# A change to a kernel

A Trainium2 kernel in raw Bass. Each change is traced through the code before it is run; then its result is given, and at the end why.

## The inputs

From the reference program:

~~~python
kernel_name = 'mk_seq_preln_d2_jaxref_r8_b5bab5'
~~~

The reference program's inputs, by name, type and shape:

~~~text
L0_attn_seq: float32 [2, 1024, 128]
L0_attn_ln_g: float32 [128]
L0_attn_ln_b: float32 [128]
L0_attn_in_proj_w: float32 [512, 128]
L0_attn_conv_w: float32 [256, 4]
L0_attn_conv_b: float32 [256]
L0_attn_x_proj_w: float32 [40, 256]
L0_attn_dt_proj_w: float32 [256, 8]
L0_attn_dt_proj_b: float32 [256]
L0_attn_A_log: float32 [256, 16]
L0_attn_D: float32 [256]
L0_attn_out_proj_w: float32 [128, 256]
L0_attn_res_scale: float32 []
L0_ffn_gate_W: float32 [128, 8]
L0_ffn_gate_b: float32 [8]
L0_ffn_W1: float32 [8, 128, 256]
L0_ffn_b1: float32 [8, 256]
L0_ffn_W2: float32 [8, 256, 128]
L0_ffn_b2: float32 [8, 128]
L0_ffn_ln_gamma: float32 [128]
L0_ffn_ln_beta: float32 [128]
L1_attn_Wq: float32 [6, 128, 128]
L1_attn_Wk: float32 [6, 128, 128]
L1_attn_bq: float32 [6, 128]
L1_attn_bk: float32 [6, 128]
L1_attn_ln1_w: float32 [6, 128]
L1_attn_ln1_b: float32 [6, 128]
L1_attn_ln2_w: float32 [6, 128]
L1_attn_ln2_b: float32 [6, 128]
L1_attn_ln3_w: float32 [6, 128]
L1_attn_ln3_b: float32 [6, 128]
L1_attn_W1: float32 [6, 512, 128]
L1_attn_b1: float32 [6, 512]
L1_attn_W2: float32 [6, 128, 512]
L1_attn_b2: float32 [6, 128]
L1_ffn_w_gate: float32 [352, 128]
L1_ffn_w_up: float32 [352, 128]
L1_ffn_w_down: float32 [128, 352]
~~~

## The kernel

This version passes the check below. Parts that the changes do not touch are left out, as marked.

~~~python
from contextlib import ExitStack
import concourse.bass as bass
from concourse import mybir
F32 = mybir.dt.float32
BF16 = mybir.dt.bfloat16
ALU = mybir.AluOpType
ACT = mybir.ActivationFunctionType
AX = mybir.AxisListType
T, D, NT = 2048, 128, 16
B, L, RT = 2, 1024, 8
NL, NHEAD, DH = 6, 16, 8
SPLIT = 9 * DH
EPS = 1e-5
ISD = float(1.0 / (8.0 ** 0.5))
WCOLS = 256 + 512 + 512 + 7 * 128 + 6
MIDS = [(2.5, 2.0), (1.75, 1.0), (1.25, 1.0), (0.75, 1.0), (0.25, 1.0)]
class Stream:
    def __init__(self, sems, name):
        self.sems, self.name, self.ops, self.seen = sems, name, [], {}
    def wait(self, *marks):
        for m in marks:
            if m is not None and self.seen.get(m[0], 0) < m[1]:
                self.seen[m[0]] = m[1]
                sem, v = self.sems.get(m[0]), m[1]
                self.ops.append([lambda e, sem=sem, v=v: e.wait_ge(sem, v), None, 0])
    def do(self, fn):
        self.ops.append([fn, None, 0])
    def sig(self, fn, name, by=1):
        sem = self.sems.get(name)
        mark = self.sems.bump(name, by)
        self.ops.append([lambda e: fn(e).then_inc(sem, by), name, 1])
        self.last = mark
        return mark
    def link(self, fn):
        m = self.sig(fn, self.name + "_chain")
        self.wait(m)
        return m
    def play(self, e):
        for op in self.ops:
            op[0](e)
class Sems:
    def __init__(self, nc, ctx):
        self.nc, self.ctx, self.made, self.count = nc, ctx, {}, {}
    def get(self, name):
        if name not in self.made:
            self.made[name] = self.ctx.enter_context(self.nc.semaphore("s_" + name))
            self.count[name] = 0
        return self.made[name]
    def bump(self, name, by):
        self.count[name] += by
        return (name, self.count[name])
POOLW = 224
LAG, LAGP = 2, 3
def build(nc, io):
    ctx = ExitStack()
    with ctx:
        sems = Sems(nc, ctx)
        PE, ACTE, DVE, POOL, SP = (Stream(sems, n) for n in ("pe", "act", "dve", "pool", "sp"))
        streams = (PE, ACTE, DVE, POOL, SP)
        def sbuf(c, name, shape, dt=F32):
            return c.enter_context(nc.sbuf_tensor(name, shape, dt))
        bank = [ctx.enter_context(nc.psum_tensor(f"bank{i}", [128, 1024], F32)) for i in range(4)]
        def pb(i):
            return bank[i // 2][:, (i % 2) * 512:(i % 2) * 512 + 512]
        def load(dst, src, name, *after):
            SP.wait(*after)
            return SP.sig(lambda e: e.dma_start(dst, src), name, 16)
        def fence(*dmas):
            marks = list(dmas)
            for s in (ACTE, DVE, POOL, PE):
                if s is PE:
                    PE.wait(*marks)
                marks.append(s.sig(FENCE[s.name], "fence_" + s.name))
            for s in streams:
                s.wait(*marks)
        X = sbuf(ctx, "X", [128, NT, D])
        ident = sbuf(ctx, "ident", [128, 128])
# ... lines 78 to 81 left out
        m_x = load(X[:, :, :], io["x"].rearrange("(n p) d -> p n d", p=128), "ld_x")
        m_id = load(ident[:, :], io["ident"], "ld_id")
        m_cst = load(cst[:, :], io["cst"], "ld_cst")
        FENCE = {
# ... lines 86 to 96 left out
        CO = io["cols"]
        def c_(name, a=0, n=None):
            o, w = CO[name]
            n = w if n is None else n
            return cst[:, o + a:o + a + n]
        def layernorm(src, dst, n, c, tag, after):
            st = sbuf(c, tag + "_st", [128, n, 6])
            mv = sbuf(c, tag + "_mv", [128, n, 2])
            va = sbuf(c, tag + "_va", [128, n])
            rs = sbuf(c, tag + "_rs", [128, n])
            nb = sbuf(c, tag + "_nb", [128, n])
            out, rstd = [None] * n, {}
            def stats(q):
                w = slice(4 * q, 4 * q + 4)
                for i in range(4 * q, 4 * q + 4):
                    DVE.wait(*(after[i] if isinstance(after, dict) else after))
                    m = DVE.sig(lambda e, i=i: nc.vector.bn_stats(st[:, i, :], src[:, i, :]), "bn")
                DVE.wait(m)
                for i in range(4 * q, 4 * q + 4):
                    m = DVE.sig(lambda e, i=i: nc.vector.bn_aggr(mv[:, i, :], st[:, i, :]), "bn")
                DVE.wait(m)
                v = DVE.sig(lambda e: nc.vector.tensor_scalar(va[:, w], mv[:, w, 1], EPS, None, ALU.add), "ln_var")
                POOL.wait(v)
                rstd[q] = POOL.sig(lambda e: nc.gpsimd.tensor_tensor(rs[:, w], va[:, w], mhalf[:, 0:4], ALU.pow), "ln_rstd")
            def apply(q):
                w = slice(4 * q, 4 * q + 4)
                DVE.wait(rstd[q])
                m = DVE.sig(lambda e: nc.vector.scalar_tensor_tensor(nb[:, w], mv[:, w, 0], -1.0, rs[:, w], ALU.mult, ALU.mult), "ln_nb")
                ACTE.wait(m)
                for i in range(4 * q, 4 * q + 4):
                    if i % 2 == 0:
                        out[i] = DVE.sig(lambda e, i=i: nc.vector.tensor_scalar(
                            dst[:, i, :], src[:, i, :], mv[:, i, 0:1], rs[:, i:i + 1], ALU.subtract, ALU.mult), "ln_out")
                    else:
                        out[i] = ACTE.sig(lambda e, i=i: nc.scalar.activation(
                            dst[:, i, :], src[:, i, :], ACT.Identity, bias=nb[:, i:i + 1], scale=rs[:, i:i + 1]), "ln_out_act")
            for q in range(n // 4 + 1):
                if q < n // 4:
                    stats(q)
                if q:
                    apply(q - 1)
            DVE.wait(out[-1], out[-2])
            return out
        def transpose_all(src, done, banks, evac):
            outs = []
            for j in range(4):
                k = banks[j % len(banks)]
                if j >= len(banks):
                    PE.wait(outs[j - len(banks)])
                for t in range(4):
                    i = 4 * j + t
                    PE.wait(done[i])
                    f = lambda e, i=i, k=k, t=t: nc.tensor.transpose(pb(k)[:, t * 128:t * 128 + 128], src[:, i, :], ident[:, :])
                    m = PE.sig(f, "tr") if t == 3 else PE.do(f)
                outs.append(evac(j, pb(k), m))
            return outs
        pa = ExitStack()
        Z = sbuf(pa, "Z", [128, 2, T])
        SQ = sbuf(pa, "SQ", [128, NT, D])
        XS = sbuf(pa, "XS", [128, 2, T])
        DT = sbuf(pa, "DT", [128, 2, T])
        U = sbuf(pa, "U", [128, 2, T])
        BC3 = sbuf(pa, "BC3", [96, T], BF16)
        Aneg = sbuf(pa, "Aneg", [128, 32])
        sel = sbuf(pa, "sel", [96, 32, 128], BF16)
        pa2 = ExitStack()
        XT = sbuf(pa2, "XT", [128, T])
        XI = sbuf(pa2, "XI", [128, 2, 2, 3 + L])
        wa = sbuf(pa2, "wa", [128, io["wa"].shape[1]])
        T1 = sbuf(pa2, "T1", [128, T])
        T2 = sbuf(pa2, "T2", [128, T])
        XN = T1[:, :].rearrange("p (n d) -> p n d", n=NT)
        m_wa = load(wa[:, :], io["wa"], "ld_wa")
        DVE.wait(m_cst, m_wa)
        ACTE.wait(m_cst)
        PE.wait(m_wa)
        WAO = io["wa_cols"]
        def w_(name, a=0, n=None):
            o, w = WAO[name]
            n = w if n is None else n
            return wa[:, o + a:o + a + n]
        m_sq = layernorm(X, SQ, NT, pa2, "ln0", [m_x])
        m_xn = layernorm(SQ, XN, NT, pa2, "ln1", {i: [m] for i, m in enumerate(m_sq)})
        def evac_xt(j, p, m):
            DVE.wait(m)
            return DVE.sig(lambda e: nc.vector.tensor_scalar(XT[:, j * 512:j * 512 + 512], p, c_("ln_g"), c_("ln_b"),
                                                             ALU.mult, ALU.add), "xt")
        m_xt = transpose_all(XN, m_xn, [0, 1], evac_xt)
        m_pad = DVE.sig(lambda e: nc.vector.memset(XI[:, :, :, 0:3], 0.0), "pad")
        m_A = ACTE.sig(lambda e: nc.scalar.activation(Aneg[:, :], c_("A_log"), ACT.Exp), "Aexp")
        DVE.wait(m_A)
        m_A = DVE.sig(lambda e: nc.vector.tensor_scalar(Aneg[:, :], Aneg[:, :], -1.0, None, ALU.mult), "Aneg")
        m_sel = DVE.sig(lambda e: nc.vector.tensor_copy(
            sel[:, :, :], w_("e3")[0:96, :].unsqueeze(2).to_broadcast([96, 32, 128])), "sel")
        free = {}
        m_in = {}
        n = 0
        for j in range(4):
            PE.wait(m_xt[j])
            for ec in range(4):
                k = 2 + n % 4
                n += 1
                PE.wait(free.get(k))
                m = PE.sig(lambda e, j=j, ec=ec, k=k: nc.tensor.matmul(
                    pb(k), w_("in_proj", ec * 128, 128), XT[:, j * 512:j * 512 + 512], start=True, stop=True), "inproj")
                ACTE.wait(m)
                if ec < 2:
                    b, o = j // 2, 3 + (j % 2) * 512
                    dst = XI[:, ec, b, o:o + 512]
                else:
                    dst = Z[:, ec - 2, j * 512:j * 512 + 512]
                free[k] = m_in[ec, j] = ACTE.sig(lambda e, dst=dst, k=k: nc.scalar.activation(dst, pb(k), ACT.Copy), "inproj_out")
        DVE.wait(m_pad)
        m_xs = {}
        for c in range(2):
            for b in range(2):
                acc = XS[:, c, b * L:b * L + L]
                DVE.wait(m_in[c, 2 * b + 1])
                cw = c_("conv_w")[:, c * 4:c * 4 + 4]
                DVE.link(lambda e, c=c, b=b, acc=acc, cw=cw: nc.vector.tensor_scalar(
                    acc, XI[:, c, b, 0:L], cw[:, 0:1], c_("conv_b", c, 1), ALU.mult, ALU.add))
                for k in range(1, 4):
                    m = DVE.link(lambda e, c=c, b=b, acc=acc, cw=cw, k=k: nc.vector.scalar_tensor_tensor(
                        acc, XI[:, c, b, k:k + L], cw[:, k:k + 1], acc, ALU.mult, ALU.add))
                m_xs[c, b] = m
        def silu_gate(x, t1, m, mult_into, tag):
            ACTE.wait(m)
            me = ACTE.sig(lambda e: nc.scalar.activation(t1, x, ACT.Exp, scale=-1.0), tag)
            DVE.wait(me)
            DVE.link(lambda e: nc.vector.tensor_scalar(t1, t1, 1.0, None, ALU.add))
            DVE.link(lambda e: nc.vector.reciprocal(t1, t1))
            return DVE.link(lambda e: nc.vector.tensor_tensor(mult_into, x, t1, ALU.mult))
        m_silu = {}
        for c in range(2):
            for b in range(2):
                s = slice(b * L, b * L + L)
                tt = (T1 if c == 0 else T2)[:, s]
                ACTE.wait(m_xt[-1])
                m_silu[c, b] = silu_gate(XS[:, c, s], tt, m_xs[c, b], XS[:, c, s], "xsilu")
        m_bc = []
        m_dr = []
        DR = XT
        for j in range(4):
            b = j // 2
            PE.wait(m_silu[0, b], m_silu[1, b], free.get(2 + j), m_in[3, 3])
            for c in range(2):
                f = lambda e, c=c, j=j: nc.tensor.matmul(pb(2 + j)[0:96, :], w_("xp_bc", c * 96, 96),
                                                         XS[:, c, j * 512:j * 512 + 512], start=(c == 0), stop=(c == 1))
                m = PE.sig(f, "xproj") if c else PE.do(f)
            m_bc.append(m)
        for j in range(4):
            PE.wait(m_xt[3], m_dr[j - 2] if j >= 2 else None)
            for c in range(2):
                f = lambda e, c=c, j=j: nc.tensor.matmul(pb(j % 2)[0:8, :], w_("xp_dt", c * 8, 8),
                                                         XS[:, c, j * 512:j * 512 + 512], start=(c == 0), stop=(c == 1))
                m = PE.sig(f, "xproj_dt") if c else PE.do(f)
            ACTE.wait(m)
            m_dr.append(ACTE.sig(lambda e, j=j: nc.scalar.activation(DR[0:8, j * 512:j * 512 + 512], pb(j % 2)[0:8, :], ACT.Copy), "dr"))
        HB = sbuf(pa2, "HB", [96, T], BF16)
        MB = sbuf(pa2, "MB", [96, T], BF16)
        for j in range(4):
            s = slice(j * 512, j * 512 + 512)
            p = pb(2 + j)
            DVE.wait(m_bc[j])
            DVE.link(lambda e, p=p, s=s: nc.vector.tensor_copy(HB[:, s], p[0:96, :]))
            DVE.do(lambda e, s=s: nc.vector.tensor_copy(BC3[0:32, s], HB[0:32, s]))
            DVE.link(lambda e, p=p, s=s: nc.vector.tensor_tensor(T1[0:96, s], p[0:96, :], HB[:, s], ALU.subtract))
            m_bc[j] = DVE.link(lambda e, s=s: nc.vector.tensor_copy(MB[:, s], T1[0:96, s]))
            DVE.do(lambda e, s=s: nc.vector.tensor_copy(BC3[32:64, s], MB[32:64, s]))
            m_bc3 = DVE.link(lambda e, s=s: nc.vector.tensor_tensor(BC3[64:96, s], T1[64:96, s], MB[64:96, s], ALU.subtract))
        for c in range(2):
            for j in range(4):
                s = slice(j * 512, j * 512 + 512)
                k = 2 + (4 * c + j) % 4
                PE.wait(m_bc3, m_dr[j], free.get(k))
                m = PE.sig(lambda e, c=c, s=s, k=k: nc.tensor.matmul(pb(k), w_("dtw", c * 128, 128)[0:8, :], DR[0:8, s],
                                                                     start=True, stop=True), "dtproj")
                DVE.wait(m)
                free[k] = DVE.link(lambda e, c=c, s=s, k=k: nc.vector.tensor_scalar(DT[:, c, s], pb(k), c_("dt_b", c, 1), None, ALU.add))
        m_u = None
        for c in range(2):
            v, q, t1, t2 = DT[:, c, :], U[:, c, :], T1[:, :], T2[:, :]
            ACTE.wait(free[2], free[3], free[4], free[5], m_u)
            m = ACTE.sig(lambda e, v=v: nc.scalar.activation(T1[:, :], v, ACT.Abs), "sp_abs")
            ACTE.wait(m)
            m = ACTE.sig(lambda e: nc.scalar.activation(T1[:, :], T1[:, :], ACT.Exp, scale=-1.0), "sp_exp")
            DVE.wait(m)
            m = DVE.link(lambda e: nc.vector.tensor_scalar(T2[:, :], T1[:, :], 1.0, None, ALU.add))
            DVE.link(lambda e: nc.vector.scalar_tensor_tensor(T1[:, :], T2[:, :], 1.0, T1[:, :], ALU.subtract, ALU.subtract))
            ACTE.wait(m)
            m = ACTE.sig(lambda e, q=q: nc.scalar.activation(q, T2[:, :], ACT.Ln), "sp_ln")
            DVE.wait(m)
            DVE.link(lambda e: nc.vector.reciprocal(T2[:, :], T2[:, :]))
            DVE.link(lambda e: nc.vector.tensor_tensor(T1[:, :], T1[:, :], T2[:, :], ALU.mult))
            DVE.link(lambda e, q=q: nc.vector.tensor_tensor(T1[:, :], q, T1[:, :], ALU.subtract))
            DVE.link(lambda e, v=v: nc.vector.scalar_tensor_tensor(v, v, 0.0, T1[:, :], ALU.max, ALU.add))
            m_u = DVE.link(lambda e, c=c, v=v, q=q: nc.vector.tensor_tensor(q, v, XS[:, c, :], ALU.mult))
        fence(m_sel)
        pa2.close()
        ps = ExitStack()
        NB = 4
        dA = sbuf(ps, "dA", [128, NB, L])
        dB = sbuf(ps, "dB", [128, NB, L])
        hs = sbuf(ps, "hs", [128, 2, L])
        hC = sbuf(ps, "hC", [128, NB, L])
        Bs = sbuf(ps, "Bs", [128, 2, L])
        ow = sbuf(ps, "ow", [128, 2, 128])
        m_ow = load(ow[:, :, :], io["ow"].rearrange("p (c d) -> p c d", c=2), "ld_ow")
        C2 = [bank[2], bank[3]]
        m_scan, m_mulC, m_y, m_da, m_db, m_bs = {}, {}, {}, {}, {}, {}
        u = 0
        prev_c = None
        m_y2 = {}
        for b in range(2):
            for s in range(16):
                g = b * 16 + s
                sl = lambda half, b=b: slice(b * L + half * 512, b * L + half * 512 + 512)
                PE.wait(m_bs.get(g - 1))
                for half in range(2):
                    f = lambda e, s=s, half=half, sl=sl: nc.tensor.matmul(
                        bank[2][:, half * 512:half * 512 + 512], sel[:, s, :], BC3[:, sl(half)], start=True, stop=True)
                    m = PE.sig(f, "bcast_b") if half else PE.do(f)
                ACTE.wait(m, m_db.get((g - 2, 1)))
                m_bs[g] = ACTE.sig(lambda e, g=g: nc.scalar.activation(Bs[:, g % 2, :], bank[2][:, :], ACT.Copy), "b_rows")
                PE.wait(m_mulC.get((g - 1, 1)))
                for half in range(2):
                    f = lambda e, s=s, half=half, sl=sl: nc.tensor.matmul(
                        bank[3][:, half * 512:half * 512 + 512], sel[:, 16 + s, :], BC3[:, sl(half)], start=True, stop=True)
                    mc = PE.sig(f, "bcast_c") if half else PE.do(f)
                for c in range(2):
                    k = (2 * g + c) % NB
                    pk = divmod(2 * g + c - NB, 2)
                    tok = slice(b * L, b * L + L)
                    ACTE.wait(m_scan.get(pk))
                    m_da[g, c] = ACTE.sig(lambda e, c=c, s=s, k=k, tok=tok: nc.scalar.activation(
                        dA[:, k, :], DT[:, c, tok], ACT.Exp, scale=Aneg[:, c * 16 + s:c * 16 + s + 1]), "decay")
                    POOL.wait(m_bs[g], m_scan.get(pk))
                    m_db[g, c] = POOL.sig(lambda e, c=c, g=g, k=k, tok=tok: nc.gpsimd.tensor_tensor(
                        dB[:, k, :], U[:, c, tok], Bs[:, g % 2, :], ALU.mult), "drive")
                    DVE.wait(m_da[g, c], m_db[g, c])
                    m_scan[g, c] = DVE.sig(lambda e, k=k, c=c: nc.vector.tensor_tensor_scan(
                        hs[:, c, :], dA[:, k, :], dB[:, k, :], 0.0, ALU.mult, ALU.add), "scan")
                    DVE.wait(m_scan[g, c], mc, m_y.get(pk))
                    m_mulC[g, c] = DVE.sig(lambda e, k=k, c=c: nc.vector.tensor_tensor(
                        hC[:, k, :], bank[3][:, :], hs[:, c, :], ALU.mult), "mulC")
                def ysum(g, c):
                    PE.wait(m_mulC[g, c])
                    k = (2 * g + c) % NB
                    if g % 16 == 0:
                        PE.wait(m_y2.get((g // 16 - 1, c)))
                    for half in range(2):
                        f = lambda e, c=c, k=k, half=half, g=g: nc.tensor.matmul(
                            bank[c][:, half * 512:half * 512 + 512], ident[:, :], hC[:, k, half * 512:half * 512 + 512],
                            start=(g % 16 == 0), stop=(g % 16 == 15))
                        m = PE.sig(f, "ysum") if half else PE.do(f)
                    m_y[g, c] = m
                for c in range(2):
                    if prev_c is not None:
                        ysum(prev_c, c)
                prev_c = g
                if s == 15:
                    for c in range(2):
                        ysum(g, c)
                    prev_c = None
                    for c in range(2):
                        tok = slice(b * L, b * L + L)
                        DVE.wait(m_y[g, c])
                        m_y2[b, c] = DVE.link(lambda e, c=c, tok=tok: nc.vector.scalar_tensor_tensor(
                            XS[:, c, tok], XS[:, c, tok], c_("D", c, 1), bank[c][:, :], ALU.mult, ALU.add))
        for b in range(2):
            tok = slice(b * L, b * L + L)
            for c in range(2):
                z = Z[:, c, tok]
                m = silu_gate(z, dA[:, 2 * (b % 2) + c, :], m_scan[31, 1], z, "zsilu")
                m_yz = DVE.link(lambda e, c=c, tok=tok, z=z: nc.vector.tensor_tensor(XS[:, c, tok], XS[:, c, tok], z, ALU.mult))
            for i in range(8 * b, 8 * b + 8):
                k = 4 + (i // 4) % 2
                if i % 4 == 0:
                    PE.wait(m_yz, m_ow, m_mulC[31, 1], m_bs[31], free.get(k))
                for c in range(2):
                    f = lambda e, i=i, c=c, k=k: nc.tensor.matmul(
                        pb(k)[:, (i % 4) * 128:(i % 4) * 128 + 128], XS[:, c, i * 128:i * 128 + 128], ow[:, c, :],
                        start=(c == 0), stop=(c == 1))
                    m = PE.sig(f, "outproj") if c else PE.do(f)
                if i % 4 == 3:
                    j = i - 3
                    DVE.link(lambda e, j=j: nc.vector.tensor_tensor(X[:, j:j + 4, :], X[:, j:j + 4, :], SQ[:, j:j + 4, :], ALU.add))
                    DVE.wait(m)
                    free[k] = DVE.link(lambda e, j=j, k=k: nc.vector.scalar_tensor_tensor(
                        X[:, j:j + 4, :], pb(k).rearrange("p (n d) -> p n d", n=4), c_("res"), X[:, j:j + 4, :], ALU.mult, ALU.add))
        fence()
        ps.close()
        pa.close()
        free = {}
# ... lines 391 to 400 left out
        m_mb = load(mb[:, :], io["moe_bc"], "ld_mb")
        PE.wait(("ld_w1", 16), m_w, m_gw, m_b2e)
        DVE.wait(m_mb)
        POOL.wait(m_mb)
        R = sbuf(pm, "R", [128, NT, D])
        RTr = sbuf(pm, "RTr", [128, T])
        m_r = layernorm(X, R, NT, pm, "ln2", [])
        def evac_plain(dst, name):
            def evac(j, p, m):
                ACTE.wait(m)
                return ACTE.sig(lambda e: nc.scalar.activation(dst[:, j * 512:j * 512 + 512], p, ACT.Copy), name)
            return evac
# ... lines 413 to 418 left out
        OH = [sbuf(pm, "OH0", [128, NT, 8]), sbuf(pm, "OH1", [128, NT, 8])]
        VT = sbuf(pm, "VT", [128, 2, NT])
        kk = sbuf(pm, "kk", [128, NT])
        def bc8(a):
            return a.unsqueeze(2).to_broadcast([128, NT, 8])
        def rep(a):
            return a.unsqueeze(1).to_broadcast([128, NT, 8])
        gate_b, order8 = mb[:, 0:8], c_("order8")
        DVE.wait(m)
        V = nc.vector
# ... lines 429 to 446 left out
        EO = [sbuf(pm, "EO0", [128, NT, D]), sbuf(pm, "EO1", [128, NT, D])]
        OT = sbuf(pm, "OT", [8, T])
        HS = sbuf(pm, "HS", [128, 3, 2, 512])
        BO = sbuf(pm, "BO", [128, NT, D])
        BT = sbuf(pm, "BT", [128, T])
# ... lines 452 to 522 left out
        free = {}
        pt = ExitStack()
        CP, CG = 512, 1024 - POOLW
        rel = sbuf(pt, "rel", [128, 1920])
        WL = sbuf(pt, "WL", [128, 2, WCOLS])
        H = sbuf(pt, "H", [128, 2, 2, RT, 129])
        QS = sbuf(pt, "QS", [128, 3, NHEAD, 512], BF16)
        KS = sbuf(pt, "KS", [128, 2, NHEAD, L], BF16)
        NE = 4
        E = sbuf(pt, "E", [128, NE, L])
        acc = sbuf(pt, "acc", [128, 2, L])
        ET = sbuf(pt, "ET", [128, L])
        PQ = sbuf(pt, "PQ", [128, 6, 512], BF16)
        QF = sbuf(pt, "QF", [128, 2, 2, 128])
# ... lines 537 to 544 left out
        NM, ZS, RZ = sm[:, 0:4], sm[:, 4:12], sm[:, 12:20]
# ... lines 546 to 552 left out
        G = nc.gpsimd
# ... lines 554 to 561 left out
        def wl(l, name, a, n):
            return WL[:, l % 2, wo[name] + a:wo[name] + a + n]
# ... lines 564 to 727 left out
        def advance():
            for x in list(bg):
                try:
                    next(x)
                except StopIteration:
                    bg.remove(x)
# ... lines 734 to 740 left out
        N = len(heads)
# ... lines 742 to 763 left out
        def recip(g):
            DVE.wait(m_ex[g], m_dg.get(g - 8), m_wg.get(g - 8))
            m_rz[g] = DVE.sig(lambda e: V.reciprocal(RZ[:, g % 8:g % 8 + 1], ZS[:, g % 8:g % 8 + 1]), "rz")
# ... lines 767 to 813 left out
        I_, NBL = 352, 22
        XN = sbuf(pf, "XF", [128, NT, D])
        XQ = sbuf(pf, "XQ", [128, NT, D])
        XQT = sbuf(pf, "XQT", [128, T])
# ... lines 818 to 825 left out
        QA = sbuf(pf, "QA", [128, 2, T])
        QP = sbuf(pf, "QP", [128, 2, T])
        QC = sbuf(pf, "QC", [128, 2, 2, 128])
# ... lines 829 to 851 left out
        m1 = quant(wg[:, :, :].rearrange("p n d -> p (n d)"), wq[:, :, :].rearrange("p n d -> p (n d)"), 768, [m_fw])
# ... lines 853 to 875 left out
        GT = 2
        HH = sbuf(pf, "HH", [128, 2, GT, I_])
        HQ = sbuf(pf, "HQ", [128, 2, GT, I_])
        ee = sbuf(pf, "ee", [128, 2, I_])
        HT = sbuf(pf, "HT", [128, 2, 3, 128])
# ... lines 881 to 918 left out
        NG = NT // GT
# ... lines 920 to 941 left out
def kernel(**inputs):
# ... lines 943 to 956 left out
    def per_chan(a):
        return a.reshape(-1, 128).T
    def rows(a):
        return np.broadcast_to(a.reshape(1, -1), (128, a.size))
# ... lines 961 to 972 left out
    e3 = np.zeros((96, 32), f32)
    e3[np.arange(96), np.arange(96) % 32] = 1.0
    wa, wa_cols = cols([
        ("in_proj", g[p + "in_proj_w"].T),
        ("xp_bc", np.concatenate([bc, bc, bc], axis=2).transpose(1, 0, 2).reshape(128, 192)),
        ("xp_dt", xp[:, :, 0:8].transpose(1, 0, 2).reshape(128, 16)),
        ("dtw", g[p + "dt_proj_w"].T), ("e3", e3),
    ])
# ... lines 981 to 1001 left out
    io = {k: nc.dram_tensor("in_" + k, v.shape, F32, kind="ExternalInput").ap() for k, v in arrays.items()}
    io["cols"], io["wa_cols"] = cst_cols, wa_cols
    io["scratch"] = nc.dram_tensor("scratch", (2, 2, 6, 128, 512), BF16, kind="Internal").ap()
    io["out"] = nc.dram_tensor("out_0", (2048, 128), F32, kind="ExternalOutput").ap()
# ... lines 1006 to 1009 left out
~~~

## The check

Each version is built for the chip and then run in the instruction-level simulator with its race detector on. The run must end, and the outputs must be finite and agree with the reference within bounds. A version can fail by a data race, a semaphore race, a deadlock, NaN or inf, wrong values, a read of memory that it has not written, or a refusal by the build. The simulator fills memory that was never written with NaN and refuses most reads of bytes that still belong to an earlier tile. The race detector takes semaphore waits and drains, with what follows from them, as order. Queue order serves between TensorE's matmuls and transposes, except in the row-tile case below; on another engine it does not order a compute instruction's write after an earlier compute instruction's read, whatever the distance. It also counts as data races, when nothing orders them, two engines on one PSUM bank and 32-partition quadrant, reads included; two matmuls from different row tiles of one tiling mode into one bank and quadrant; and two Pool instructions in which different Q7 cores both read or both write the same 16 partitions, the cores being counted from each operand's start partition. A wait on an engine's compute instruction covers its earlier compute instructions. Most reads of SBUF or PSUM bytes last written under another tensor's name are refused, padding included.

## Change 1, to the kernel above

~~~diff
--- before.py
+++ after.py
@@ -152,240 +152,269 @@
             return outs
         pa = ExitStack()
         Z = sbuf(pa, "Z", [128, 2, T])
-        SQ = sbuf(pa, "SQ", [128, NT, D])
         XS = sbuf(pa, "XS", [128, 2, T])
         DT = sbuf(pa, "DT", [128, 2, T])
         U = sbuf(pa, "U", [128, 2, T])
         BC3 = sbuf(pa, "BC3", [96, T], BF16)
         Aneg = sbuf(pa, "Aneg", [128, 32])
         sel = sbuf(pa, "sel", [96, 32, 128], BF16)
-        pa2 = ExitStack()
-        XT = sbuf(pa2, "XT", [128, T])
-        XI = sbuf(pa2, "XI", [128, 2, 2, 3 + L])
-        wa = sbuf(pa2, "wa", [128, io["wa"].shape[1]])
-        T1 = sbuf(pa2, "T1", [128, T])
-        T2 = sbuf(pa2, "T2", [128, T])
-        XN = T1[:, :].rearrange("p (n d) -> p n d", n=NT)
+        wa = sbuf(pa, "wa", [128, io["wa"].shape[1]])
+        ow = sbuf(pa, "ow", [128, 2, 128])
+        SQ = sbuf(pa, "SQ", [128, RT, D])
+        XI = sbuf(pa, "XI", [128, 2, 3 + L])
+        T1 = sbuf(pa, "T1", [128, 2, L])
+        T2 = sbuf(pa, "T2", [128, 2, L])
+        MB = sbuf(pa, "MB", [96, 512], BF16)
+        NB = 3
+        dA = sbuf(pa, "dA", [128, NB, L])
+        dB = sbuf(pa, "dB", [128, NB, L])
+        hC = sbuf(pa, "hC", [128, NB, L])
+        hs = sbuf(pa, "hs", [128, 2, L])
+        Bs = sbuf(pa, "Bs", [128, 2, L])
+        Cs = sbuf(pa, "Cs", [128, 2, L])
+        XN = T1[:, 0, :].rearrange("p (n d) -> p n d", n=RT)
+        XT = T2[:, 0, :]
+        DR = XI[0:8, 0, 0:L]
+        V, A_, G = nc.vector, nc.scalar, nc.gpsimd
         m_wa = load(wa[:, :], io["wa"], "ld_wa")
-        DVE.wait(m_cst, m_wa)
-        ACTE.wait(m_cst)
-        PE.wait(m_wa)
+        m_ow = load(ow[:, :, :], io["ow"].rearrange("p (c d) -> p c d", c=2), "ld_ow")
         WAO = io["wa_cols"]
         def w_(name, a=0, n=None):
             o, w = WAO[name]
             n = w if n is None else n
             return wa[:, o + a:o + a + n]
-        m_sq = layernorm(X, SQ, NT, pa2, "ln0", [m_x])
-        m_xn = layernorm(SQ, XN, NT, pa2, "ln1", {i: [m] for i, m in enumerate(m_sq)})
-        def evac_xt(j, p, m):
-            DVE.wait(m)
-            return DVE.sig(lambda e: nc.vector.tensor_scalar(XT[:, j * 512:j * 512 + 512], p, c_("ln_g"), c_("ln_b"),
-                                                             ALU.mult, ALU.add), "xt")
-        m_xt = transpose_all(XN, m_xn, [0, 1], evac_xt)
-        m_pad = DVE.sig(lambda e: nc.vector.memset(XI[:, :, :, 0:3], 0.0), "pad")
-        m_A = ACTE.sig(lambda e: nc.scalar.activation(Aneg[:, :], c_("A_log"), ACT.Exp), "Aexp")
-        DVE.wait(m_A)
-        m_A = DVE.sig(lambda e: nc.vector.tensor_scalar(Aneg[:, :], Aneg[:, :], -1.0, None, ALU.mult), "Aneg")
-        m_sel = DVE.sig(lambda e: nc.vector.tensor_copy(
-            sel[:, :, :], w_("e3")[0:96, :].unsqueeze(2).to_broadcast([96, 32, 128])), "sel")
-        free = {}
-        m_in = {}
-        n = 0
-        for j in range(4):
-            PE.wait(m_xt[j])
+        m_bank = {}
+        m_ready, m_out0 = {}, {}
+        def prelude(b, banks, m_x, before):
+            T0 = b * L
+            turn = [0]
+            def take():
+                k = banks[turn[0] % len(banks)]
+                turn[0] += 1
+                PE.wait(m_bank.get(k))
+                return k
+            for s in (PE, ACTE, DVE, POOL):
+                s.wait(*before)
+            Xb = X[:, b * RT:b * RT + RT, :]
+            m_sq = layernorm(Xb, SQ, RT, pa, f"ln0{b}", m_x)
+            yield
+            m_xn = layernorm(SQ, XN, RT, pa, f"ln1{b}", {i: [m] for i, m in enumerate(m_sq)})
+            yield
+            ACTE.wait(m_cst)
+            m_xt = []
+            for j in range(2):
+                k = take()
+                for t in range(4):
+                    PE.wait(m_xn[4 * j + t])
+                    f = lambda e, j=j, t=t, k=k: nc.tensor.transpose(pb(k)[:, t * 128:t * 128 + 128], XN[:, 4 * j + t, :], ident[:, :])
+                    m = PE.sig(f, "tr") if t == 3 else PE.do(f)
+                ACTE.wait(m)
+                m_bank[k] = ACTE.sig(lambda e, j=j, k=k: A_.activation(XT[:, j * 512:j * 512 + 512], pb(k), ACT.Identity,
+                                                                      bias=c_("ln_b"), scale=c_("ln_g")), "xt")
+                m_xt.append(m_bank[k])
+            POOL.wait(*m_xn[-2:])
+            m_out0[b] = POOL.sig(lambda e: G.tensor_tensor(Xb, Xb, SQ[:, :, :], ALU.add), "seq_res")
+            yield
+            m_pad = DVE.sig(lambda e: V.memset(XI[:, :, 0:3], 0.0), "pad")
+            PE.wait(m_wa)
+            m_xi = {}
             for ec in range(4):
-                k = 2 + n % 4
-                n += 1
-                PE.wait(free.get(k))
-                m = PE.sig(lambda e, j=j, ec=ec, k=k: nc.tensor.matmul(
-                    pb(k), w_("in_proj", ec * 128, 128), XT[:, j * 512:j * 512 + 512], start=True, stop=True), "inproj")
+                for j in range(2):
+                    k = take()
+                    PE.wait(m_xt[j])
+                    m = PE.sig(lambda e, j=j, ec=ec, k=k: nc.tensor.matmul(
+                        pb(k), w_("in_proj", ec * 128, 128), XT[:, j * 512:j * 512 + 512], start=True, stop=True), "inproj")
+                    m_lastin = m
+                    ACTE.wait(m, m_pad)
+                    if ec < 2:
+                        f = lambda e, ec=ec, j=j, k=k: A_.activation(XI[:, ec, 3 + j * 512:3 + j * 512 + 512], pb(k), ACT.Copy)
+                    else:
+                        f = lambda e, ec=ec, j=j, k=k: A_.activation(Z[:, ec - 2, T0 + j * 512:T0 + j * 512 + 512], pb(k), ACT.Silu)
+                    m_bank[k] = ACTE.sig(f, "inproj_out")
+                if ec < 2:
+                    m_xi[ec] = m_bank[k]
+                yield
+            tok = slice(T0, T0 + L)
+            DVE.wait(m_pad, m_cst)
+            m_cv = []
+            for c in range(2):
+                acc = XS[:, c, tok]
+                DVE.wait(m_xi[c])
+                cw = c_("conv_w")[:, c * 4:c * 4 + 4]
+                DVE.link(lambda e, c=c, acc=acc, cw=cw: V.tensor_scalar(
+                    acc, XI[:, c, 0:L], cw[:, 0:1], c_("conv_b", c, 1), ALU.mult, ALU.add))
+                for k in range(1, 4):
+                    m = DVE.link(lambda e, c=c, acc=acc, cw=cw, k=k: V.scalar_tensor_tensor(
+                        acc, XI[:, c, k:k + L], cw[:, k:k + 1], acc, ALU.mult, ALU.add))
+                m_cv.append(m)
+                if b:
+                    yield
+            for c in range(2):
+                ACTE.wait(m_cv[c])
+                m_xs = ACTE.sig(lambda e, c=c: A_.activation(XS[:, c, tok], XS[:, c, tok], ACT.Silu), "xsilu")
+            yield
+            PE.wait(m_xs)
+            for j in range(2):
+                k = take()
+                s = slice(T0 + j * 512, T0 + j * 512 + 512)
+                for c in range(2):
+                    f = lambda e, c=c, k=k, s=s: nc.tensor.matmul(pb(k)[0:96, :], w_("xp_bc", c * 96, 96), XS[:, c, s], start=(c == 0), stop=(c == 1))
+                    m = PE.sig(f, "xproj") if c else PE.do(f)
+                t1 = T1[0:96, 1, j * 512:j * 512 + 512]
                 ACTE.wait(m)
-                if ec < 2:
-                    b, o = j // 2, 3 + (j % 2) * 512
-                    dst = XI[:, ec, b, o:o + 512]
-                else:
-                    dst = Z[:, ec - 2, j * 512:j * 512 + 512]
-                free[k] = m_in[ec, j] = ACTE.sig(lambda e, dst=dst, k=k: nc.scalar.activation(dst, pb(k), ACT.Copy), "inproj_out")
-        DVE.wait(m_pad)
-        m_xs = {}
-        for c in range(2):
-            for b in range(2):
-                acc = XS[:, c, b * L:b * L + L]
-                DVE.wait(m_in[c, 2 * b + 1])
-                cw = c_("conv_w")[:, c * 4:c * 4 + 4]
-                DVE.link(lambda e, c=c, b=b, acc=acc, cw=cw: nc.vector.tensor_scalar(
-                    acc, XI[:, c, b, 0:L], cw[:, 0:1], c_("conv_b", c, 1), ALU.mult, ALU.add))
-                for k in range(1, 4):
-                    m = DVE.link(lambda e, c=c, b=b, acc=acc, cw=cw, k=k: nc.vector.scalar_tensor_tensor(
-                        acc, XI[:, c, b, k:k + L], cw[:, k:k + 1], acc, ALU.mult, ALU.add))
-                m_xs[c, b] = m
-        def silu_gate(x, t1, m, mult_into, tag):
-            ACTE.wait(m)
-            me = ACTE.sig(lambda e: nc.scalar.activation(t1, x, ACT.Exp, scale=-1.0), tag)
-            DVE.wait(me)
-            DVE.link(lambda e: nc.vector.tensor_scalar(t1, t1, 1.0, None, ALU.add))
-            DVE.link(lambda e: nc.vector.reciprocal(t1, t1))
-            return DVE.link(lambda e: nc.vector.tensor_tensor(mult_into, x, t1, ALU.mult))
-        m_silu = {}
-        for c in range(2):
-            for b in range(2):
-                s = slice(b * L, b * L + L)
-                tt = (T1 if c == 0 else T2)[:, s]
-                ACTE.wait(m_xt[-1])
-                m_silu[c, b] = silu_gate(XS[:, c, s], tt, m_xs[c, b], XS[:, c, s], "xsilu")
-        m_bc = []
-        m_dr = []
-        DR = XT
-        for j in range(4):
-            b = j // 2
-            PE.wait(m_silu[0, b], m_silu[1, b], free.get(2 + j), m_in[3, 3])
+                m = ACTE.sig(lambda e, k=k, s=s: A_.activation(BC3[:, s], pb(k)[0:96, :], ACT.Copy), "bc_hi")
+                DVE.wait(m)
+                m = m_bank[k] = DVE.sig(lambda e, k=k, s=s, t1=t1: V.tensor_tensor(t1, pb(k)[0:96, :], BC3[:, s], ALU.subtract), "bc_rest")
+                ACTE.wait(m, m_mb[0])
+                m = ACTE.sig(lambda e, t1=t1: A_.activation(MB[:, :], t1, ACT.Copy), "bc_mid")
+                DVE.wait(m)
+                DVE.do(lambda e, s=s: V.tensor_copy(BC3[32:64, s], MB[32:64, :]))
+                m_bc = m_mb[0] = DVE.sig(lambda e, s=s, j=j: V.tensor_tensor(
+                    BC3[64:96, s], T1[64:96, 1, j * 512:j * 512 + 512], MB[64:96, :], ALU.subtract), "bc_low")
+                k = take()
+                for c in range(2):
+                    f = lambda e, c=c, k=k, s=s: nc.tensor.matmul(pb(k)[0:8, :], w_("xp_dt", c * 8, 8), XS[:, c, s], start=(c == 0), stop=(c == 1))
+                    m = PE.sig(f, "xproj_dt") if c else PE.do(f)
+                ACTE.wait(m, m_cv[1])
+                m_dr = m_bank[k] = ACTE.sig(lambda e, j=j, k=k: A_.activation(DR[:, j * 512:j * 512 + 512], pb(k)[0:8, :], ACT.Copy), "dr")
+                yield
             for c in range(2):
-                f = lambda e, c=c, j=j: nc.tensor.matmul(pb(2 + j)[0:96, :], w_("xp_bc", c * 96, 96),
-                                                         XS[:, c, j * 512:j * 512 + 512], start=(c == 0), stop=(c == 1))
-                m = PE.sig(f, "xproj") if c else PE.do(f)
-            m_bc.append(m)
-        for j in range(4):
-            PE.wait(m_xt[3], m_dr[j - 2] if j >= 2 else None)
+                for j in range(2):
+                    k = take()
+                    PE.wait(m_dr)
+                    m = PE.sig(lambda e, c=c, j=j, k=k: nc.tensor.matmul(
+                        pb(k), w_("dtw", c * 128, 128)[0:8, :], DR[:, j * 512:j * 512 + 512], start=True, stop=True), "dtproj")
+                    ACTE.wait(m, m_bc)
+                    ACTE.do(lambda e, c=c, j=j, k=k: A_.activation(DT[:, c, T0 + j * 512:T0 + j * 512 + 512], pb(k), ACT.Relu, bias=c_("dt_b", c, 1)))
+                    m_bank[k] = ACTE.sig(lambda e, c=c, j=j, k=k: A_.activation(T1[:, c, j * 512:j * 512 + 512], pb(k), ACT.Abs, bias=c_("dt_b", c, 1)), "dt_abs")
+                m_ab = m_bank[k]
+                yield
+                ACTE.wait(m_ab)
+                m = ACTE.sig(lambda e, c=c: A_.activation(T1[:, c, :], T1[:, c, :], ACT.Exp, scale=-1.0), "dt_exp")
+                DVE.wait(m, m_lastin)
+                m = DVE.link(lambda e, c=c: V.tensor_scalar(T2[:, c, :], T1[:, c, :], 1.0, None, ALU.add))
+                m1 = DVE.link(lambda e, c=c: V.scalar_tensor_tensor(T1[:, c, :], T2[:, c, :], 1.0, T1[:, c, :], ALU.subtract, ALU.subtract))
+                ACTE.wait(m1)
+                m = ACTE.sig(lambda e, c=c: A_.activation(T2[:, c, :], T2[:, c, :], ACT.Ln), "dt_ln")
+                yield
+                DVE.wait(m)
+                DVE.link(lambda e, c=c: V.tensor_tensor(T2[:, c, :], T2[:, c, :], T1[:, c, :], ALU.subtract))
+                m_dt = DVE.link(lambda e, c=c: V.tensor_tensor(DT[:, c, tok], DT[:, c, tok], T2[:, c, :], ALU.add))
+                POOL.wait(m_dt, m_xs)
+                m_u = POOL.sig(lambda e, c=c: G.tensor_tensor(U[:, c, tok], DT[:, c, tok], XS[:, c, tok], ALU.mult), "dt_x")
+                yield
+            m_ready[b] = [m_dt, m_u, m_bc, m_bank[banks[0]], m_bank[banks[-1]]]
+        m_mb = [None]
+        def finish(b):
+            tok = slice(b * L, b * L + L)
+            g = 16 * b + 15
             for c in range(2):
-                f = lambda e, c=c, j=j: nc.tensor.matmul(pb(j % 2)[0:8, :], w_("xp_dt", c * 8, 8),
-                                                         XS[:, c, j * 512:j * 512 + 512], start=(c == 0), stop=(c == 1))
-                m = PE.sig(f, "xproj_dt") if c else PE.do(f)
-            ACTE.wait(m)
-            m_dr.append(ACTE.sig(lambda e, j=j: nc.scalar.activation(DR[0:8, j * 512:j * 512 + 512], pb(j % 2)[0:8, :], ACT.Copy), "dr"))
-        HB = sbuf(pa2, "HB", [96, T], BF16)
-        MB = sbuf(pa2, "MB", [96, T], BF16)
-        for j in range(4):
-            s = slice(j * 512, j * 512 + 512)
-            p = pb(2 + j)
-            DVE.wait(m_bc[j])
-            DVE.link(lambda e, p=p, s=s: nc.vector.tensor_copy(HB[:, s], p[0:96, :]))
-            DVE.do(lambda e, s=s: nc.vector.tensor_copy(BC3[0:32, s], HB[0:32, s]))
-            DVE.link(lambda e, p=p, s=s: nc.vector.tensor_tensor(T1[0:96, s], p[0:96, :], HB[:, s], ALU.subtract))
-            m_bc[j] = DVE.link(lambda e, s=s: nc.vector.tensor_copy(MB[:, s], T1[0:96, s]))
-            DVE.do(lambda e, s=s: nc.vector.tensor_copy(BC3[32:64, s], MB[32:64, s]))
-            m_bc3 = DVE.link(lambda e, s=s: nc.vector.tensor_tensor(BC3[64:96, s], T1[64:96, s], MB[64:96, s], ALU.subtract))
-        for c in range(2):
-            for j in range(4):
-                s = slice(j * 512, j * 512 + 512)
-                k = 2 + (4 * c + j) % 4
-                PE.wait(m_bc3, m_dr[j], free.get(k))
-                m = PE.sig(lambda e, c=c, s=s, k=k: nc.tensor.matmul(pb(k), w_("dtw", c * 128, 128)[0:8, :], DR[0:8, s],
-                                                                     start=True, stop=True), "dtproj")
-                DVE.wait(m)
-                free[k] = DVE.link(lambda e, c=c, s=s, k=k: nc.vector.tensor_scalar(DT[:, c, s], pb(k), c_("dt_b", c, 1), None, ALU.add))
-        m_u = None
-        for c in range(2):
-            v, q, t1, t2 = DT[:, c, :], U[:, c, :], T1[:, :], T2[:, :]
-            ACTE.wait(free[2], free[3], free[4], free[5], m_u)
-            m = ACTE.sig(lambda e, v=v: nc.scalar.activation(T1[:, :], v, ACT.Abs), "sp_abs")
-            ACTE.wait(m)
-            m = ACTE.sig(lambda e: nc.scalar.activation(T1[:, :], T1[:, :], ACT.Exp, scale=-1.0), "sp_exp")
-            DVE.wait(m)
-            m = DVE.link(lambda e: nc.vector.tensor_scalar(T2[:, :], T1[:, :], 1.0, None, ALU.add))
-            DVE.link(lambda e: nc.vector.scalar_tensor_tensor(T1[:, :], T2[:, :], 1.0, T1[:, :], ALU.subtract, ALU.subtract))
-            ACTE.wait(m)
-            m = ACTE.sig(lambda e, q=q: nc.scalar.activation(q, T2[:, :], ACT.Ln), "sp_ln")
-            DVE.wait(m)
-            DVE.link(lambda e: nc.vector.reciprocal(T2[:, :], T2[:, :]))
-            DVE.link(lambda e: nc.vector.tensor_tensor(T1[:, :], T1[:, :], T2[:, :], ALU.mult))
-            DVE.link(lambda e, q=q: nc.vector.tensor_tensor(T1[:, :], q, T1[:, :], ALU.subtract))
-            DVE.link(lambda e, v=v: nc.vector.scalar_tensor_tensor(v, v, 0.0, T1[:, :], ALU.max, ALU.add))
-            m_u = DVE.link(lambda e, c=c, v=v, q=q: nc.vector.tensor_tensor(q, v, XS[:, c, :], ALU.mult))
-        fence(m_sel)
-        pa2.close()
-        ps = ExitStack()
-        NB = 4
-        dA = sbuf(ps, "dA", [128, NB, L])
-        dB = sbuf(ps, "dB", [128, NB, L])
-        hs = sbuf(ps, "hs", [128, 2, L])
-        hC = sbuf(ps, "hC", [128, NB, L])
-        Bs = sbuf(ps, "Bs", [128, 2, L])
-        ow = sbuf(ps, "ow", [128, 2, 128])
-        m_ow = load(ow[:, :, :], io["ow"].rearrange("p (c d) -> p c d", c=2), "ld_ow")
-        C2 = [bank[2], bank[3]]
-        m_scan, m_mulC, m_y, m_da, m_db, m_bs = {}, {}, {}, {}, {}, {}
-        u = 0
-        prev_c = None
-        m_y2 = {}
+                DVE.wait(m_y[g, c], m_ready[b][1])
+                m_y2[b, c] = DVE.link(lambda e, c=c: V.scalar_tensor_tensor(
+                    XS[:, c, tok], XS[:, c, tok], c_("D", c, 1), bank[c][:, :], ALU.mult, ALU.add))
+            yield
+            for c in range(2):
+                m_yz = DVE.link(lambda e, c=c: V.tensor_tensor(XS[:, c, tok], XS[:, c, tok], Z[:, c, tok], ALU.mult))
+                yield
+            PE.wait(m_ow)
+            for q in range(2):
+                k = 6 + q
+                PE.wait(m_yz, m_bank.get(k))
+                for t in range(4):
+                    i = 8 * b + 4 * q + t
+                    for c in range(2):
+                        f = lambda e, i=i, c=c, k=k, t=t: nc.tensor.matmul(
+                            pb(k)[:, t * 128:t * 128 + 128], XS[:, c, i * 128:i * 128 + 128], ow[:, c, :], start=(c == 0), stop=(c == 1))
+                        m = PE.sig(f, "outproj") if (c, t) == (1, 3) else PE.do(f)
+                j = 8 * b + 4 * q
+                DVE.wait(m, m_out0[b])
+                m_bank[k] = DVE.sig(lambda e, j=j, k=k: V.scalar_tensor_tensor(
+                    X[:, j:j + 4, :], pb(k).rearrange("p (n d) -> p n d", n=4), c_("res"), X[:, j:j + 4, :], ALU.mult, ALU.add), "x1")
+                yield
+        m_scan, m_mulC, m_y, m_da, m_db, m_bs, m_cs, m_y2 = {}, {}, {}, {}, {}, {}, {}, {}
+        m_bcb = [None]
+        side = []
+        def aside(n):
+            for _ in range(n):
+                for x in list(side):
+                    try:
+                        next(x)
+                    except StopIteration:
+                        side.remove(x)
+        ACTE.wait(m_cst)
+        m_A = ACTE.sig(lambda e: A_.activation(Aneg[:, :], c_("A_log"), ACT.Exp), "Aexp")
+        DVE.wait(m_A, m_wa)
+        m_A = DVE.sig(lambda e: V.tensor_scalar(Aneg[:, :], Aneg[:, :], -1.0, None, ALU.mult), "Aneg")
+        m_sel = DVE.sig(lambda e: V.tensor_copy(sel[:, :, :], w_("e3")[0:96, :].unsqueeze(2).to_broadcast([96, 32, 128])), "sel")
+        for _ in prelude(0, [4, 5, 6, 7], [m_x], []):
+            pass
+        side.append(prelude(1, [6, 7], [m_x], m_ready[0]))
+        PE.wait(m_sel)
+        ACTE.wait(m_A)
+        def ysum(g, c):
+            PE.wait(m_mulC[g, c])
+            k = (2 * g + c) % NB
+            if g % 16 == 0:
+                PE.wait(m_y2.get((g // 16 - 1, c)))
+            for half in range(2):
+                f = lambda e, half=half: nc.tensor.matmul(
+                    bank[c][:, half * 512:half * 512 + 512], ident[:, :], hC[:, k, half * 512:half * 512 + 512],
+                    start=(g % 16 == 0), stop=(g % 16 == 15))
+                m = PE.sig(f, "ysum") if half else PE.do(f)
+            m_y[g, c] = m
+        def spread(g, row, dst, old, name):
+            b = g // 16
+            PE.wait(m_bcb[0])
+            for half in range(2):
+                sl = slice(b * L + half * 512, b * L + half * 512 + 512)
+                f = lambda e, half=half, sl=sl: nc.tensor.matmul(
+                    bank[2][:, half * 512:half * 512 + 512], sel[:, row, :], BC3[:, sl], start=True, stop=True)
+                m = PE.sig(f, "bcast") if half else PE.do(f)
+            ACTE.wait(m, *old)
+            m_bcb[0] = ACTE.sig(lambda e: A_.activation(dst, bank[2][:, :], ACT.Copy), name)
+            return m_bcb[0]
         for b in range(2):
+            while b and side:
+                aside(1)
+            if b:
+                side.append(finish(0))
+            PE.wait(*m_ready[b])
+            ACTE.wait(*m_ready[b])
+            tok = slice(b * L, b * L + L)
             for s in range(16):
                 g = b * 16 + s
-                sl = lambda half, b=b: slice(b * L + half * 512, b * L + half * 512 + 512)
-                PE.wait(m_bs.get(g - 1))
-                for half in range(2):
-                    f = lambda e, s=s, half=half, sl=sl: nc.tensor.matmul(
-                        bank[2][:, half * 512:half * 512 + 512], sel[:, s, :], BC3[:, sl(half)], start=True, stop=True)
-                    m = PE.sig(f, "bcast_b") if half else PE.do(f)
-                ACTE.wait(m, m_db.get((g - 2, 1)))
-                m_bs[g] = ACTE.sig(lambda e, g=g: nc.scalar.activation(Bs[:, g % 2, :], bank[2][:, :], ACT.Copy), "b_rows")
-                PE.wait(m_mulC.get((g - 1, 1)))
-                for half in range(2):
-                    f = lambda e, s=s, half=half, sl=sl: nc.tensor.matmul(
-                        bank[3][:, half * 512:half * 512 + 512], sel[:, 16 + s, :], BC3[:, sl(half)], start=True, stop=True)
-                    mc = PE.sig(f, "bcast_c") if half else PE.do(f)
+                m_bs[g] = spread(g, s, Bs[:, g % 2, :], [m_db.get((g - 2, 0)), m_db.get((g - 2, 1))], "b_rows")
                 for c in range(2):
-                    k = (2 * g + c) % NB
-                    pk = divmod(2 * g + c - NB, 2)
-                    tok = slice(b * L, b * L + L)
+                    n = 2 * g + c
+                    k = n % NB
+                    pk = divmod(n - NB, 2)
                     ACTE.wait(m_scan.get(pk))
-                    m_da[g, c] = ACTE.sig(lambda e, c=c, s=s, k=k, tok=tok: nc.scalar.activation(
+                    m_da[g, c] = ACTE.sig(lambda e, c=c, s=s, k=k, tok=tok: A_.activation(
                         dA[:, k, :], DT[:, c, tok], ACT.Exp, scale=Aneg[:, c * 16 + s:c * 16 + s + 1]), "decay")
-                    POOL.wait(m_bs[g], m_scan.get(pk))
-                    m_db[g, c] = POOL.sig(lambda e, c=c, g=g, k=k, tok=tok: nc.gpsimd.tensor_tensor(
+                    if c == 0:
+                        m_cs[g] = spread(g, 16 + s, Cs[:, g % 2, :], [m_mulC.get((g - 2, 0)), m_mulC.get((g - 2, 1))], "c_rows")
+                    POOL.wait(m_bs[g], m_scan.get(pk), *m_ready[b])
+                    m_db[g, c] = POOL.sig(lambda e, c=c, g=g, k=k, tok=tok: G.tensor_tensor(
                         dB[:, k, :], U[:, c, tok], Bs[:, g % 2, :], ALU.mult), "drive")
+                    if g and c == 0:
+                        ysum(g - 1, 0)
+                    elif g:
+                        ysum(g - 1, 1)
                     DVE.wait(m_da[g, c], m_db[g, c])
-                    m_scan[g, c] = DVE.sig(lambda e, k=k, c=c: nc.vector.tensor_tensor_scan(
+                    m_scan[g, c] = DVE.sig(lambda e, k=k, c=c: V.tensor_tensor_scan(
                         hs[:, c, :], dA[:, k, :], dB[:, k, :], 0.0, ALU.mult, ALU.add), "scan")
-                    DVE.wait(m_scan[g, c], mc, m_y.get(pk))
-                    m_mulC[g, c] = DVE.sig(lambda e, k=k, c=c: nc.vector.tensor_tensor(
-                        hC[:, k, :], bank[3][:, :], hs[:, c, :], ALU.mult), "mulC")
-                def ysum(g, c):
-                    PE.wait(m_mulC[g, c])
-                    k = (2 * g + c) % NB
-                    if g % 16 == 0:
-                        PE.wait(m_y2.get((g // 16 - 1, c)))
-                    for half in range(2):
-                        f = lambda e, c=c, k=k, half=half, g=g: nc.tensor.matmul(
-                            bank[c][:, half * 512:half * 512 + 512], ident[:, :], hC[:, k, half * 512:half * 512 + 512],
-                            start=(g % 16 == 0), stop=(g % 16 == 15))
-                        m = PE.sig(f, "ysum") if half else PE.do(f)
-                    m_y[g, c] = m
-                for c in range(2):
-                    if prev_c is not None:
-                        ysum(prev_c, c)
-                prev_c = g
-                if s == 15:
-                    for c in range(2):
-                        ysum(g, c)
-                    prev_c = None
-                    for c in range(2):
-                        tok = slice(b * L, b * L + L)
-                        DVE.wait(m_y[g, c])
-                        m_y2[b, c] = DVE.link(lambda e, c=c, tok=tok: nc.vector.scalar_tensor_tensor(
-                            XS[:, c, tok], XS[:, c, tok], c_("D", c, 1), bank[c][:, :], ALU.mult, ALU.add))
-        for b in range(2):
-            tok = slice(b * L, b * L + L)
-            for c in range(2):
-                z = Z[:, c, tok]
-                m = silu_gate(z, dA[:, 2 * (b % 2) + c, :], m_scan[31, 1], z, "zsilu")
-                m_yz = DVE.link(lambda e, c=c, tok=tok, z=z: nc.vector.tensor_tensor(XS[:, c, tok], XS[:, c, tok], z, ALU.mult))
-            for i in range(8 * b, 8 * b + 8):
-                k = 4 + (i // 4) % 2
-                if i % 4 == 0:
-                    PE.wait(m_yz, m_ow, m_mulC[31, 1], m_bs[31], free.get(k))
-                for c in range(2):
-                    f = lambda e, i=i, c=c, k=k: nc.tensor.matmul(
-                        pb(k)[:, (i % 4) * 128:(i % 4) * 128 + 128], XS[:, c, i * 128:i * 128 + 128], ow[:, c, :],
-                        start=(c == 0), stop=(c == 1))
-                    m = PE.sig(f, "outproj") if c else PE.do(f)
-                if i % 4 == 3:
-                    j = i - 3
-                    DVE.link(lambda e, j=j: nc.vector.tensor_tensor(X[:, j:j + 4, :], X[:, j:j + 4, :], SQ[:, j:j + 4, :], ALU.add))
-                    DVE.wait(m)
-                    free[k] = DVE.link(lambda e, j=j, k=k: nc.vector.scalar_tensor_tensor(
-                        X[:, j:j + 4, :], pb(k).rearrange("p (n d) -> p n d", n=4), c_("res"), X[:, j:j + 4, :], ALU.mult, ALU.add))
+                    DVE.wait(m_scan[g, c], m_cs[g], m_y.get(pk))
+                    m_mulC[g, c] = DVE.sig(lambda e, k=k, c=c, g=g: V.tensor_tensor(
+                        hC[:, k, :], Cs[:, g % 2, :], hs[:, c, :], ALU.mult), "mulC")
+                if s or not b:
+                    aside(2 if b == 0 else 1)
+        for c in range(2):
+            ysum(31, c)
+        while side:
+            aside(1)
+        for _ in finish(1):
+            pass
         fence()
-        ps.close()
         pa.close()
         free = {}
         pm = ExitStack()
@@ -425,7 +454,6 @@
             return a.unsqueeze(1).to_broadcast([128, NT, 8])
         gate_b, order8 = mb[:, 0:8], c_("order8")
         DVE.wait(m)
-        V = nc.vector
         DVE.link(lambda e: V.tensor_tensor(GL[:, :, :], pb(2)[:, 0:128].rearrange("p (n e) -> p n e", e=8), rep(gate_b), ALU.add))
         DVE.link(lambda e: V.tensor_reduce(kk[:, :], GL[:, :, :], AX.X, ALU.max))
         m = DVE.link(lambda e: V.tensor_tensor(GL[:, :, :], GL[:, :, :], bc8(kk[:, :]), ALU.subtract))
@@ -550,7 +578,6 @@
         m_wl = {}
         m_wl[0] = load(WL[:, 0, :], io["wl"][0, :, :], "ld_wl0")
         m_wl[1] = load(WL[:, 1, :], io["wl"][1, :, :], "ld_wl1")
-        G = nc.gpsimd
         m_z = POOL.sig(lambda e: G.memset(QS[64:128, :, :, :].bitcast(F32), 0.0), "zrows")
         m_z = POOL.sig(lambda e: G.memset(KS[64:128, :, :, :].bitcast(F32), 0.0), "zrows")
         POOL.wait(m_z)
~~~

### Trace

1. The hunks, in order.
 - Hunk 1: `SQ` shrinks to [128, 8, 128]. `wa`, `ow`, `XI`, `T1`, `T2`, `MB`, `dA`, `dB`, `hC`, `hs`, `Bs` and a new `Cs` all go into `pa`, with `NB = 3`. `XN`, `XT` and `DR` become views of `T1`, `T2` and `XI`.
 - The front part becomes a generator `prelude(b, banks, ...)`, using banks 4-7 for b=0 and 6-7 for b=1. The scan loop interleaves it with `aside`. `finish(b)` uses banks 6-7, and `spread` uses `bank[2]` (4 and 5).
 - Silu replaces the exp/reciprocal gate. Softplus is rewritten. Pool takes `seq_res` and `dt_x`.
 - Hunks 2 and 3 drop the later `V = nc.vector` and `G = nc.gpsimd`, now set earlier.

2. Space. In bytes per partition: `X` and `ident` 8704; `Z`, `XS`, `DT`, `U` 65536; `BC3` 4096; `Aneg` 128; `sel` 8192; `wa` 1008 columns, 4032; `ow` 1024; `SQ` 4096; `XI` 8216; `T1` and `T2` 16384; `MB` 1024; `dA`, `dB`, `hC` 36864; `hs`, `Bs`, `Cs` 24576; four layernorm sets 1408. The sum is 184280. The Trainium skill gives about 208 KiB usable, 212992. `cst` and its neighbours are left out but have some 28 KB, so space is not the likely fault.

3. Removed waits. `DVE.wait(m_cst, m_wa)` becomes `DVE.wait(m_A, m_wa)`, where `m_A` comes from ACT after `m_cst`, so `cst` is still covered. Pool's `ln_rstd` follows `ln_var` on DVE, hence the same wait. `PE.wait(m_wa)` moves behind the transposes, which do not read `wa`. The wait for `ident` is not on a printed line and is not touched.

4. Banks. For b=0, `take` runs 4,5 (transposes), 6,7,4,5,6,7,4,5 (in_proj), 6,7,4,5 (xproj and dt), then 6,7,4,5 (dtproj). Does `spread` overwrite bank 5 while ACT reads it? `m_ready[0]` names `m_bank[4]` and `m_bank[7]`, not bank 5. But bank 5's last read is the final `dt_abs`; `dt_exp` waits on it through `m_ab`, and `m_dt` follows. `PE.wait(*m_ready[b])` therefore covers bank 5.

5. Banks 6 and 7 for b=1: `take` waits on the shared `m_bank`, and `while b and side` drains `prelude(1)` before `finish(0)` is added. Ordered.

6. Reuse of `SQ` in `prelude(1)`. Pool's `seq_res` read for b=0 must precede the new `ln0` writes. DVE and ACT wait on `m_ready[0]`, which holds `m_u`, a later Pool instruction. Closed.

7. `XI` and `DR`. The `dr` write waits on `m_cv[1]`, so the convolution has finished reading. The b=1 pad memset follows `m_dt`, which follows every dtproj matmul. `T1[:, 1]` goes from `bc_rest` to `dt_abs`, with `ACTE.wait(m, m_bc)` between. `T2[:, 0]`, which is `XT`, is overwritten only after `DVE.wait(m, m_lastin)`. All closed.

8. Scan ring, NB=3. n=3 (g=1, c=1) uses slot 0 with pk=(0,0). ACT and Pool wait on `m_scan[0,0]`. The `hC` write waits on `m_y[0,0]`, which `ysum(g - 1, 0)` set while c=0 of g=1 was traced. At n=62, slot 2, pk=(29,1) was set by `ysum(29,1)` during g=30. `Cs` waits on `m_mulC` of g-2. `hs[:, c, :]` is rewritten after the `mulC` of g-1 read it on the same queue; for c=0 at g=1, is that ordered? `DVE.wait` on `m_cs[1]`, `m_da` and `m_db` alone does not name `mulC[0,0]`.

9. Following that question: `scan[1,0]` has n=2 and pk=(-1,1), absent. However, `mulC[0,0]` precedes `scan[0,1]` on DVE, and `DVE.wait(m_scan[0,1], ...)` is executed before `mulC[0,1]`. A wait on a later DVE instruction covers `mulC[0,0]`. For c=1, `scan[1,1]` follows `DVE.wait(m_scan[1,0], ...)`, which covers `mulC[0,1]`. Closed.

10. Softplus: `T2 = 1 + e`, `T1 = (T2 - 1) - e`, then ln(T2) minus T1. Only the division of a rounding-size term by T2 is dropped. The values stay close.

11. Deferred evaluation. `Stream.do` and `sig` store lambdas, and `play` runs `op[0](e)` later, so a free name in a lambda has its value at play time. Which free names are rebound in `build` afterwards? The transposes in `prelude` read `nc.tensor.transpose(pb(k)[...], XN[:, 4 * j + t, :], ident[:, :])` with defaults only for j, t and k. `XN` is free and belongs to `build`.

12. Further down, in the same function at the same indent, stands `XN = sbuf(pf, "XF", [128, NT, D])`. The old code passed the view as `transpose_all(XN, ...)`, so its lambda read the parameter `src`, fixed at the call. That protection is gone. `layernorm(SQ, XN, ...)` still binds `dst` at the call, so `ln1` writes `T1[:, 0, :]`.

13. Could `play` run before the rebinding? The lines that call `play` are left out. The sections share the same five streams, and no printed line between the `prelude` calls and the `XF` line plays them; the streams keep collecting ops throughout. Queues played once at the end is the reading the structure supports.

14. Effect: the first transpose reads `XF[:, 0, :]`. The index is legal, since `XF` is [128, 16, 128]. `XF` belongs to a late pool allocated after `pa` closed, so its bytes probably fall where `pa` begins, in `Z`. At that moment, of the buffers in `pa`, only `wa`, `ow`, `Aneg`, `sel`, `SQ`, layernorm scratch and `T1` have been written. `Z` is first written by `inproj_out`, behind these transposes. Nothing has written `XF` under that name.

15. Is it a race instead? Later writers of those bytes wait on in_proj matmuls that follow the transposes on TensorE, so the first event is the read itself. For b=1, half of `Z` would hold another tensor's data.

16. Other free names: `XT`, `DR`, `T1`, `T2`, `XS` and `SQ` were already read late in the passing version. `tok`, `Xb`, `T0` and `t1` are locals of a generator or defaults. `ysum` and `spread` take arguments. `A_` is new, and its later use is not shown. `Silu` is a ScalarE function that the Trainium skill lists.

17. Weighing: the orderings traced hold. The transposes of `prelude` take `XN` at play time, when it names `XF`, and read bytes never written. This occurs on every schedule and first in time. The forecast is a refused or unwritten read; the NaN it would spread is the consequence.

Verdict before the run: it reads memory that it has not written, or goes out of bounds (chance of passing: 6 in 100).

### Result

The version produced NaN or inf.

~~~text
NonfiniteError: bank2 has 65536 nan elements, 100%
~~~

## Trying a fix

Steps 11 to 14 found it. The 65536 elements are 128 partitions by 512 columns, the `pb(4)` half of `bank2`. The first four transposes fill it from the never-written `XF`. A repair can bind `XN` at trace time. No other free name is rebound on a printed line.

~~~diff
--- before.py
+++ after.py
@@ -207,5 +207,5 @@
                 for t in range(4):
                     PE.wait(m_xn[4 * j + t])
-                    f = lambda e, j=j, t=t, k=k: nc.tensor.transpose(pb(k)[:, t * 128:t * 128 + 128], XN[:, 4 * j + t, :], ident[:, :])
+                    f = lambda e, j=j, t=t, k=k, XN=XN: nc.tensor.transpose(pb(k)[:, t * 128:t * 128 + 128], XN[:, 4 * j + t, :], ident[:, :])
                     m = PE.sig(f, "tr") if t == 3 else PE.do(f)
                 ACTE.wait(m)
@@ -407,6 +407,5 @@
                     m_mulC[g, c] = DVE.sig(lambda e, k=k, c=c, g=g: V.tensor_tensor(
                         hC[:, k, :], Cs[:, g % 2, :], hs[:, c, :], ALU.mult), "mulC")
-                if s or not b:
-                    aside(2 if b == 0 else 1)
+                aside(2 if b == 0 else 1)
         for c in range(2):
             ysum(31, c)
~~~

The default keeps the `T1` view. A second fault was hidden: `ysum(16, c)` is traced at g=17, before `finish(0)` first runs, so `m_y2.get((0, c))` is None and TensorE may overwrite `bank[c]` under its reader. Advancing `finish(0)` at s=0 sets that mark in time; `m_y[15, c]` already exists then. All waits still name earlier marks, and no bytes are added. Left-out lines that rebind `Z`, `Cs` or `A_` remain the risk. Chance of passing: 77 in 100.

The patched version passed the check.

The run confirms that both hunks together pass; neither was tested alone, and the patched version was not run on a chip. The patch cures the fault and keeps the generators, the bank plan and Silu. It gives up only the skipped `aside` at g = 16, so `finish(0)` starts one group earlier. Another place for the first hunk is the later `XN = sbuf(pf, "XF", [128, NT, D])`, under a name of its own.

## Why change 1 failed

The rule comes from the code, Python's late binding: a free name in a stored lambda is looked up when `play` runs it. Before the change `transpose_all` received the view as an argument, and its lambda read its own parameter `src`. The NaN fill is the simulator's. A chip would be harmed: the instruction names the wrong address, so it would transpose whatever lay there (not run).

The second fault, mended in the same patch and never run alone, has its own rule: a mark fetched with `.get` orders nothing unless it is set when the wait is traced. Before the change the `m_y2` marks of b = 0 were set at s == 15, ahead of every `ysum` of b = 1.

The trace in hindsight. The forecast of a failure was right, and by the true cause; the kind it named, a read of unwritten memory, is not the one reported, since the check reported NaN. Steps 11 and 12 decided it. The result settles step 13's doubt, which rested on left-out lines: the streams play after the rebinding. It also shows that the b = 0 read gave NaN rather than a refusal. Step 14's placing in `Z` and step 15's view of b = 1 remain guesses. Step 17's "the orderings traced hold" is limited to those traced; the missing `m_y2` wait at g = 16 was never traced, though steps 8 and 9 walked that loop. The patched version passed with both places mended.

To carry over. When a rewrite inlines a helper into lambdas that are played later, check each free name for a later rebinding in the enclosing function. When work moves into generators, check that each mark fetched with `.get` has been set by then.
